# A change to a kernel

A Trainium2 kernel in Tile. Each change is traced through the code before it is run; then its result is given, and at the end why.

## The inputs

The reference program's inputs, by name, type and shape:

~~~text
x: float32 [4, 256, 64, 64]
L0_conv_smooth_w: float32 [256, 256, 3, 3]
L0_conv_smooth_b: float32 [256]
L0_conv_gn1_w: float32 [256]
L0_conv_gn1_b: float32 [256]
L0_conv_g_w: float32 [128, 256]
L0_conv_g_b: float32 [128]
L0_conv_theta_w: float32 [128, 256]
L0_conv_theta_b: float32 [128]
L0_conv_phi_w: float32 [128, 256]
L0_conv_phi_b: float32 [128]
L0_conv_w_w: float32 [256, 128]
L0_conv_w_b: float32 [256]
L0_conv_gn2_w: float32 [256]
L0_conv_gn2_b: float32 [256]
L1_conv_g_norm: float32 [1, 256, 1, 1]
L1_conv_w_qkv: float32 [384, 256]
L1_conv_w_out: float32 [256, 128]
L1_conv_b_out: float32 [256]
L1_conv_g_out: float32 [1, 256, 1, 1]
L2_conv_Wd1: float32 [8, 256]
L2_conv_bd1: float32 [8]
L2_conv_Wd2: float32 [2304, 8]
L2_conv_bd2: float32 [2304]
L2_conv_Wp1: float32 [8, 256]
L2_conv_bp1: float32 [8]
L2_conv_Wp2: float32 [65536, 8]
L2_conv_bp2: float32 [65536]
L2_conv_bias: float32 [256]
L3_conv_experts: float32 [4, 256, 256, 1, 1]
L3_conv_w1: float32 [64, 256]
L3_conv_w2: float32 [4, 64]
~~~

## The kernel

This version passes the check below. Parts that the changes do not touch are left out, as marked.

~~~python
from contextlib import ExitStack
import concourse.bass as bass
import concourse.tile as tile
from concourse import mybir
from concourse.masks import make_identity
from concourse._compat import with_exitstack
F32 = mybir.dt.float32
AF = mybir.ActivationFunctionType
ALU = mybir.AluOpType
AX = mybir.AxisListType
P = 128
NH = 2
HW = 64
N = HW * HW
# ... lines 15 to 18 left out
R = 8
# ... lines 20 to 25 left out
IY, IX = HW // MY, HW // MX
# ... lines 27 to 34 left out
class Chain:
# ... lines 36 to 47 left out
    def pending(self):
        while self.due:
# ... lines 50 to 56 left out
    def steps(self):
        credit = 0.0
        for part in (self.layers, self.pending()):
            for n in part:
# ... lines 61 to 68 left out
                while credit >= 1:
# ... lines 70 to 73 left out
def conv_preact_fast(ctx: ExitStack, tc: tile.TileContext, guard, x, wc, wtpg, ww, wqkv, wout, w1cat, wd2,
# ... lines 75 to 197 left out
    def filter_down(rows):
        for h in range(NH):
# ... lines 200 to 202 left out
            elif rows == (5,):
                nc.scalar.copy(u1[:, 5, h], w[2])
            elif rows == (1, 2):
                ends, mid = k4("ends")[:, 0:3 * NH * P], k4("mid")[:, 0:3 * NH * P]
                nc.scalar.mul(mid, w[1], 1 / 6)
                tt(ends, w[0], w[2], ALU.add)
                stt(u1[:, 1, h], ends, -1 / 6, mid, ALU.mult, ALU.subtract)
                stt(u1[:, 2, h], ends, -1 / 6, mid, ALU.mult, ALU.add)
            else:
                far, mid = k4("far")[:, 0:3 * NH * P], k4("mid2")[:, 0:3 * NH * P]
                nc.scalar.mul(far, w[2], 1 / 6)
                nc.scalar.mul(mid, w[1], 1 / 12)
                stt(far, w[0], 1 / 24, far, ALU.mult, ALU.add)
                tt(u1[:, 3, h], far, mid, ALU.add)
                tt(u1[:, 4, h], far, mid, ALU.subtract)
# ... lines 218 to 220 left out
    def filter_across(a):
        ends = u1[:, a].rearrange("p h (j o) -> p h j o", j=3)
        s, mid = (t.rearrange("p (h o) -> p h o", h=NH)
                  for t in (wk.tile([P, 512], F32, tag="inv", name="ends2"), k2("middle") if a == 4 else junk()))
# ... lines 225 to 229 left out
        nc.scalar.mul(mid, ends[:, :, 1], 0.5)
        tt(s, ends[:, :, 0], ends[:, :, 2], ALU.add)
        stt(both[0], s, 0.5, mid, ALU.mult, ALU.add)
        stt(both[1], s, 0.5, mid, ALU.mult, ALU.subtract)
# ... lines 234 to 236 left out
    def filters_across(w):
# ... lines 238 to 244 left out
        for a in range(TY):
            t = loaded[a]
            f = big[:, a % 2, n:n + (TX - 2) * NH * NH * P].rearrange("p (k h o) -> p k h o", k=TX - 2, h=NH)
            first, mid, last = (t[:, :, j, :] for j in range(3))
            for op, *args in ((tt, f[:, 0], first, last, ALU.add), (tt, f[:, 1], f[:, 0], mid, ALU.subtract),
                              (tt, f[:, 0], f[:, 0], mid, ALU.add), (stt, f[:, 2], last, 4.0, first, ALU.mult, ALU.add),
                              (stt, f[:, 3], mid, -2.0, f[:, 2], ALU.mult, ALU.add),
                              (stt, f[:, 2], mid, 2.0, f[:, 2], ALU.mult, ALU.add)):
# ... lines 253 to 364 left out
    def down(a, image, A, T, prior=None):
# ... lines 366 to 372 left out
        if a == 1:
            return [(stt, o[:, h], rows_of(k, h), -4.0, rows_of(k + 2, h), mul, add)
                    for h in range(NH) for o, k in ((A, 2), (T, 1))] + [(tt, A[:, h], A[:, h], T[:, h], add) for h in range(NH)]
        if a == 3:
            return [(tt, o[:, h], rows_of(k + 2, h), rows_of(k, h), sub) for h in range(NH) for o, k in ((A, 2), (T, 1))] + [
                (stt, A[:, h], T[:, h], 2.0, A[:, h], mul, add) for h in range(NH)]
        return [(stt, A[:, h], T[:, h], -2.0 if a == 2 else -4.0, prior[:, h], mul, add) for h in range(NH)]
    def down_plain(a, to, prior=None):
# ... lines 381 to 424 left out
    def joiner(st, factor=None):
# ... lines 426 to 433 left out
        def products(a, k, v, u):
# ... lines 435 to 446 left out
        def joined(a, k, ps):
            for oh in range(NH):
# ... lines 449 to 455 left out
                elif k == 2:
                    tt(even, one[oh], p, ALU.add)
                    tt(odd, one[oh], p, ALU.subtract)
                elif k == 0:
# ... lines 460 to 484 left out
        return products, joined, row_products, rows_joined, operations, stats
    def planar_joiner(st):
# ... lines 487 to 502 left out
        def products(a, pair, v, u):
# ... lines 504 to 515 left out
        def joined(a, pair, ps, end):
# ... lines 517 to 524 left out
            elif not end:
# ... lines 526 to 538 left out
        return products, joined, rows_joined, operations, stats, sums_of, lambda: joined_moments(st, sums, minus)
# ... lines 540 to 575 left out
    def normed_relu(b, st, hops=0):
# ... lines 577 to 583 left out
        def piece(c, h):
            cols = bass.ts(c, CH)
            if b > 0:
                tiles = bass.ts(c, IY // 4)
                for k in range(MY):
                    nc.scalar.activation(
                        image[:, h, tiles, k, :].rearrange("p i (t j) -> p i j t", j=MX),
                        outs[:, h, k].rearrange("p j (i t) -> p i j t", t=IX)[:, tiles], AF.Relu,
# ... lines 592 to 599 left out
    def convolve(w, b, pace):
# ... lines 601 to 607 left out
        products, joined, rows_joined, joining, stats, sums_of, moments = planar_joiner(st)
        rest, begun = [], []
# ... lines 610 to 613 left out
        def some(n):
            for _ in range(min(n, len(rest))):
                op, *args = rest.pop(0)
                op(*args)
                owe(1.22)
        def multiply(a, pair, v, u, after):
            ps = products(a, pair, v, u)
# ... lines 621 to 623 left out
        def join(a, pair, ps):
            dst = joined(a, pair, ps, False)
            owe(1.4)
            if pair == (3, 4):
                if a == 5:
                    some(len(rest))
                w.later(1, lambda: joined(a, pair, ps, True))
                owe(2.7)
            elif pair == (1, 2):
                pass
            elif a == 4:
                for oh in range(NH):
                    rest.extend(joining(a, oh, dst[oh]))
                for j in range(4):
                    w.later(1 + j, lambda: some(3))
# ... lines 639 to 643 left out
            elif a == 2:
                for oh in range(NH):
                    rest.extend(joining(a, oh, dst[oh]))
                for j in range(3):
                    w.later(1 + j, lambda: some(2))
            else:
                some(len(rest))
# ... lines 651 to 679 left out
    def convolve_first(w):
# ... lines 681 to 690 left out
        products, joined, row_products, rows_joined, _, stats = joiner(st)
# ... lines 692 to 707 left out
        last = [(a, k, products(a, k, v, f)) for a, k, v, f in across_all(2, ra)]
        for row, rows in ((3, rc), (4, rb)):
# ... lines 710 to 714 left out
            for i, (a, k, v, f) in enumerate(this):
                if i + 1 < TX1:
                    t = joined(*last[i + 1])
                this[i] = (a, k, products(a, k, v, f))
# ... lines 719 to 721 left out
            last = this
        y3 = row_products(5, ra)
        for i in range(1, TX1):
            t = joined(*last[i])
# ... lines 726 to 731 left out
        for oh in range(NH):
# ... lines 733 to 782 left out
    def attend(b):
# ... lines 784 to 894 left out
        for i in range(NQ * NM):
# ... lines 896 to 911 left out
            elif m == 1:
                tt(tot, probs[i - 1], probs[i], ALU.add)
            elif m > 1:
# ... lines 915 to 1019 left out
    def linear_attention(w, b, big, qT, k4, st, sh, sums):
# ... lines 1021 to 1101 left out
        last = None
        for c in range(NC):
# ... lines 1104 to 1107 left out
            elif b + 2 < B and c % 2 == 0:
# ... lines 1109 to 1115 left out
            if last is not None:
                context(c - 1, *last)
            if c + 1 < NC:
                xt = tokens(rinv, banks)
            last = this
        yield 1
        context(NC - 1, *last)
# ... lines 1123 to 1137 left out
        cmT = k2("cmT")[:, 0:P]
        tt(cmT, pe[:, 0:P], avg32, ALU.mult)
        yield None
        pw = bank("ps_w2")
        nc.tensor.matmul(pw[:, 0:NH * P], cmT, wout_s, start=True, stop=True)
        w2 = k2("w2")[:, 0:NH * P]
        stt(w2, pw[:, 0:NH * P], HD * float(HD) ** -0.5, bo_s, ALU.mult, ALU.add)
        w.settle()
        yield None
        st = stats_tile()
        def outputs(c):
            zr = sp.tile([P, 4], F32, name="zr", bufs=3)
            banks = []
            for s in range(2):
                ps = bank("ps_o").rearrange("p (j o) -> p j o", j=2)
                for j in range(2):
                    nc.tensor.matmul(ps[:, j, :], qT[:, bass.ts(4 * c + 2 * s + j, P)], w2, start=True, stop=True)
                for j in range(2):
                    nc.scalar.activation(junk()[:, 0:NH * P], ps[:, j, :], AF.Square, accum_out=zr[:, 2 * s + j:2 * s + j + 1])
                banks.append(ps)
            return zr, banks
        def root(zr):
            nc.vector.tensor_scalar(zr, zr, 1e-24, None, ALU.max)
            rsqrt(zr, zr)
        def scaled(zr, banks):
            z = k4("z").rearrange("p (j o) -> p j o", j=4)
            if alone:
                for j in range(4):
                    src = banks[j // 2][:, j % 2, :]
                    if j < 3:
                        nc.scalar.activation(z[:, j, :], src, AF.Copy, scale=zr[:, j:j + 1])
                    else:
                        nc.vector.tensor_scalar(z[:, j, :], src, zr[:, j:j + 1], None, ALU.mult)
                return z
            tt(z[:, 0:2, :], banks[0], zr[:, 0:2].unsqueeze(2).to_broadcast([P, 2, NH * P]), ALU.mult)
            for j in (2, 3):
                nc.scalar.activation(z[:, j, :], banks[1][:, j - 2, :], AF.Copy, scale=zr[:, j:j + 1])
            return z
        def added(c, z, halves=range(NH)):
            cols = bass.ts(c, 512)
            for h in halves:
                pt = bank("ps_zt")
                for j in range(4):
                    nc.tensor.transpose(pt[:, bass.ts(j, P)], z[:, j, bass.ts(h, P)], ident)
                stt(big[:, h, cols], pt, gains[:, 1, h:h + 1], big[:, h, cols], ALU.mult, ALU.add)
                nc.vector.bn_stats(st[:, h, c, :], big[:, h, cols])
        if alone:
            this, last = outputs(0), None
            root(this[0])
            for c in range(NC):
                after = outputs(c + 1) if c + 1 < NC else None
                if after is not None:
                    root(after[0])
                z = scaled(*this)
                if last is not None:
                    added(c - 1, last)
                this, last = after, z
                w.settle()
                if c in (2, 4):
                    w.fill(1)
                yield 1
            warm(2)
            added(NC - 1, last)
            w.fill(3)
            return st
        last = None
        for c in range(NC):
            zb = outputs(c)
            root(zb[0])
            yield 0.65
            if last is not None:
                added(c - 1, last)
            last = scaled(*zb)
            w.settle()
            if c in (2, 4):
                w.fill(1)
            yield 0.65
        yield 1
        added(NC - 1, last)
        return st
# ... lines 1218 to 1225 stand in the diff
        while left:
            best = None
            for engine in free:
                ready = []
                for j in left:
                    name, on, us, after, rank, emit, takes, frees = j
                    if on == engine and all(a in ends for a in after) and len(spare) >= takes:
                        at = [ends[a][1] + (0.2 if ends[a][0] != on else 0.0) for a in after]
                        ready.append((max([free[on]] + at + sorted(spare)[:takes]), rank, j))
                if ready:
                    first = min(r[0] for r in ready)
                    pick = min((r for r in ready if r[0] <= first + 0.05), key=lambda r: r[1])
                    if best is None or pick[0] < best[0]:
                        best = pick
            start, _, (name, on, us, after, rank, emit, takes, frees) = best
            left.remove(best[2])
            emit()
            free[on] = start + us
            ends[name] = on, free[on]
            spare = sorted(spare)[takes:] + [free[on] + 0.1] * len(frees)
    def generated(w, b, big, k4, st, sh, diag):
        if diag is not None:
            diag, diag_all = diag
        if diag is None:
            yield None
        mv, gm, rstd = yield from group_finish(st, avg8, 1e-5, sh, (), (0, 0) if diag is None else (0, 1))
        if diag is not None:
            w.fill(1)
        pivot = sp.tile([P, NH], F32, name="pivot", bufs=1)
        tt(pivot, sh, mv[:, :, 0], ALU.subtract)
        nb = norm_bias(gm, rstd, sh)
        off = sp.tile([P, NH], F32, name="off")
        tt(off, gm, sh, ALU.subtract)
        w1n = sp.tile([P, NH, HP], F32, name="w1n", bufs=1)
        tt(w1n, w1_s, rstd.unsqueeze(2).to_broadcast([P, NH, HP]), ALU.mult)
        hs = sp.tile([HT * HP, NC3], F32, name="hs", bufs=1)
        nc.gpsimd.memset(hs, 0.0)
        yield None
        pb1 = bank("ps_b1")
        for t in range(HT):
            for h in range(NH):
                nc.tensor.matmul(pb1[bass.ts(t, HP), 0:1], w1n[:, h, :], off[:, h:h + 1], start=(h == 0), stop=(h == NH - 1))
        b1n = sp.tile([HT * HP, 1], F32, name="b1n", bufs=1)
        tt(b1n, b1_s, pb1[0:HT * HP, 0:1], ALU.subtract)
        pk = k2("pk")
        nc.sync.dma_start(out=pk, in_=bp2)
        def load_wp2(j):
            t = pool4("wp2").rearrange("p (r o) -> p r o", r=2)
            nc.sync.dma_start(out=t, in_=wp2[:, bass.ts(j, 2), :])
            return t
        if diag is not None:
            slices = [load_wp2(j) for j in range(R // 2)]
        def hidden(g):
            blocks = list(range(g * HT, min((g + 1) * HT, N // 512)))
            ps = bank("ps_h")
            for h in range(NH):
                for t, c in enumerate(blocks):
                    nc.tensor.matmul(ps[bass.ts(t, HP), :], w1n[:, h, :], big[:, h, bass.ts(c, 512)],
                                     start=(h == 0), stop=(h == NH - 1))
            rows = slice(0, len(blocks) * HP)
            nc.scalar.activation(junk()[rows, :], ps[rows, :], AF.Relu, bias=b1n[rows, :], accum_out=hs[rows, g:g + 1])
        for c in range(N // 512):
            if c < NC3:
                hidden(c)
            h, q = c % 2, c // 2
            normed = xin[:, h, bass.ts(q, CH // HW), :], big[:, h, bass.ts(q, CH)].rearrange("p (y x) -> p y x", x=HW)
            if diag is not None and (h == 1 or q > 1):
                nc.vector.tensor_scalar(*normed, rstd[:, h:h + 1], nb[:, h:h + 1], ALU.mult, ALU.add)
            else:
                nc.scalar.activation(*normed, AF.Identity, bias=nb[:, h:h + 1], scale=rstd[:, h:h + 1])
            if c == NC3 and diag is None:
                w.settle()
                w.fill(1)
            yield 0.5
        pooled = sp.tile([HT * HP, 1], F32, name="pooled", bufs=1)
        nc.vector.tensor_reduce(pooled, hs, AX.X, ALU.add)
        pd = sp.tile([HT * HP, 2 * R], F32, name="pd", bufs=1)
        nc.vector.tensor_scalar(pd, same, pooled, 1.0 / N, ALU.mult, ALU.mult)
        yield 1
        ppl = bank("ps_pool")
        nc.tensor.matmul(ppl[:, 0:2 * R], ones[0:HT * HP, :], pd, start=True, stop=True)
        w.fill(3 if diag is None else 1)
# ... lines 1308 to 1318 left out
        if diag is not None:
# ... lines 1320 to 1339 left out
        def pointwise_added(c, res):
# ... lines 1341 to 1343 left out
                                               accum_out=sums[:, 0, oh, c:c + 1])
            def squares():
                for oh in range(NH):
                    nc.scalar.activation(junk(), big[:, oh, cols], AF.Square, bias=pivot[:, oh:oh + 1],
                                         accum_out=sums[:, 1, oh, c:c + 1])
            if diag is None:
                w.later(1, squares)
            else:
                squares()
        def taps(i, some=TAPS, over=slice(0, CH // HW)):
            c, h = PARTS[i]
            dst = dw[i].rearrange("p (y x) -> p y x", x=HW)[:, over, :]
            for ty, tx in some:
                dx = tx - 1
                x0, x1 = max(0, -dx), min(HW, HW - dx)
                k = h * 9 + 3 * ty + tx
                y = c * rows + ty
                stt(dst[:, :, x0:x1], xp[:, h, y + over.start:y + over.stop, x0 + dx:x1 + dx], dk[:, k:k + 1],
                    dst[:, :, x0:x1], ALU.mult, ALU.add)
                yield 0.66
        def mix_kernel(slices, js):
            for j in js:
                stt(pk, slices[j // 2][:, j % 2, :], pb[:, R + j:R + j + 1], pk, ALU.mult, ALU.add)
        dw = {}
        def in_order(mine):
            dw[mine[0]] = centre(mine[0])
            slices = [load_wp2(0), load_wp2(1)]
            for n, i in enumerate(mine):
                if n + 1 < len(mine):
                    dw[mine[n + 1]] = centre(mine[n + 1])
                for wait in taps(i):
                    yield wait * (EASED if n > 1 and b < B - 2 else 1)
                if n == 0:
                    for j in range(R):
                        mix_kernel(slices, [j])
                        if j % 2 == 1 and j // 2 + 2 < R // 2:
                            slices.append(load_wp2(j // 2 + 2))
                        yield 0.35
                c, h = PARTS[i]
                if h == NH - 1:
                    d = [dw[2 * c + h] for h in range(NH)]
                    for s in range(2):
                        w.later(1 + s, lambda c=c, s=s, d=d: pointwise(c, s, d))
            yield 2
            yield from w.pending()
        def halves_of_three():
            yield from w.pending()
            scaled_taps = [diag_rest[:, bass.ts(n, 512)] for n in range(TAP_TILES)]
            tiles, banks, wide = {}, {}, 63 / 64
            jobs, chain = [], []
            def job(name, engine, us, after, rank, emit, takes=0, frees=()):
                jobs.append((name, engine, us, after, rank, emit, takes, frees))
            def pixels(t):
                return t.rearrange("p (y x) -> p y x", x=HW)
            def half_tile(k, h):
                if (k // 2, h) not in tiles:
                    tiles[k // 2, h] = k4("dw")
                return tiles[k // 2, h][:, bass.ts(k % 2, 512)]
            def shifted(k, h, ty, dx):
                x0, x1 = max(0, -dx), min(HW, HW - dx)
                return x0, x1, xp[:, h, k * RB + ty:(k + 1) * RB + ty, x0 + dx:x1 + dx]
            def weight(h, t):
                return dk[:, h * 9 + 3 * t[0] + t[1]:h * 9 + 3 * t[0] + t[1] + 1]
            def middle(k, h, bank_of):
                if bank_of:
                    banks[k, h] = bank("ps_acc")
                nc.scalar.activation(pixels(banks[k, h] if bank_of else half_tile(k, h)), xin[:, h, bass.ts(k, RB), :],
                                     AF.Copy, scale=weight(h, (1, 1)))
            def on_vector(k, h, some):
                acc = banks[k, h]
                for t in some:
                    x0, x1, src = shifted(k, h, t[0], t[1] - 1)
                    to = half_tile(k, h) if t == ENDING[-1] else acc
                    stt(pixels(to)[:, :, x0:x1], src, weight(h, t), pixels(acc)[:, :, x0:x1], ALU.mult, ALU.add)
                if to is not acc:
                    del banks[k, h]
            def scaled_tap(k, h, t, n):
                x0, x1, src = shifted(k, h, t[0], t[1] - 1)
                nc.scalar.activation(pixels(scaled_taps[n])[:, :, x0:x1], src, AF.Copy, scale=weight(h, t))
            def on_pool(k, h, t, n):
# ... lines 1424 to 1436 stand in the diff
                for ty, tx in some:
                    nc.scalar.activation(diag[:, 3 * ty + tx, :], ident, AF.Copy, scale=weight(1, (ty, tx)))
            def mixing(j):
                first, last = j == 0, j == R - 1
                if first:
                    banks["pk"] = bank("ps_pk")
                acc = banks["pk"]
                stt(pk if last else acc, slices[j // 2][:, j % 2, :], pb[:, R + j:R + j + 1], pk if first else acc,
                    ALU.mult, ALU.add)
                if last:
                    del banks["pk"]
            def point(k, oh):
                ps = banks[k, "out", oh] = bank("ps_pw")
# ... lines 1450 to 1458 stand in the diff
                                               ALU.add, accum_out=sums[:, 0, oh, k:k + 1])
            def square(k, oh):
                nc.scalar.activation(junk(), big[:, oh, bass.ts(k, 512)], AF.Square, bias=pivot[:, oh:oh + 1],
                                     accum_out=sums[:, 1, oh, k:k + 1])
            for j in range(R):
                job(("mix", j), E.DVE, 0.65, [("mix", j - 1)] if j else [], -5, lambda j=j: mixing(j),
                    j == 0, ["mix"] if j == R - 1 else [])
            for n in range(3):
                job(("diag", n), E.Activation, 0.97, [], -0.85 + 0.25 * n, lambda n=n: diagonals(ALL[3 * n:3 * n + 3]))
            late = len(w.unsettled)
            for n, f in enumerate(w.unsettled):
                job(("late", n), E.Activation, 0.66, [], 4 + 1.5 * n, f, 0, ["late"])
# ... lines 1471 to 1487 stand in the diff
                    job(("qm", x), E.Activation, 0.66, [], rank - 0.9, lambda x=x: middle(*x, False))
                    for i, t in enumerate(ENDING):
                        n = len(chain)
                        job(("qt", x, i), E.Activation, 0.64, [chain[n - TAP_TILES]] if n >= TAP_TILES else [], rank - 0.9 + 0.1 * i,
                            lambda x=x, t=t, n=n: scaled_tap(*x, t, n % TAP_TILES))
                        job(("q", x, i), E.Pool, 1.32, [("qt", x, i), ("qm", x)] + chain[-1:], rank,
                            lambda x=x, t=t, n=n: on_pool(*x, t, n % TAP_TILES))
                        chain.append(("q", x, i))
                    done[x] = ("q", x, 7)
            for k in range(N // 512):
                rank = max(HALVES.index((k, h)) for h in range(NH))
                for oh in range(NH):
                    job(("out", k, oh), E.PE, 1.72, [done[k, h] for h in range(NH)] + [("mix", R - 1)] + [("out", k, 0)] * oh, rank - 0.5,
                        lambda k=k, oh=oh: point(k, oh), 1)
                    job(("sum", k, oh), E.DVE, 0.65, [("out", k, oh)], rank - 1.2, lambda k=k, oh=oh: added(k, oh), 0, ["out"])
                    job(("sq", k, oh), E.Activation, 0.85, [("sum", k, oh)], rank + 1.5, lambda k=k, oh=oh: square(k, oh))
            emit_by_start(jobs, {E.PE: 0.5, E.Activation: 0.1, E.DVE: 0.0, E.Pool: 0.0}, 8 - late)
        if diag is None:
            yield from in_order(range(len(PARTS)))
        else:
            yield from halves_of_three()
        sh2 = sp.tile([P, NH], F32, name="sh2")
        tt(sh2, sh, vec_s[:, V_L2B, :], ALU.add)
        return st, sh2
    def mixed(w, b, big, k4, st, sh, held):
        ex = []
        for j in range(NE // 2):
            ex.append(pool4("ex").rearrange("p (k o) -> p k o", k=2))
            nc.sync.dma_start(out=ex[j], in_=experts[:, bass.ts(j, 2), :])
        alone = held is None and b == B - 1
        if alone:
            w.fill(1)
        mv, gm, rstd = yield from group_finish(st, avg8, 1e-5, sh, (), (0, 1) if alone else (0, 0))
        if alone:
            warm(2)
        off = sp.tile([P, NH], F32, name="off")
        tt(off, gm, sh, ALU.subtract)
        pool = sp.tile([P, NH], F32, name="rpool", bufs=1)
        tt(pool, mv[:, :, 0], gm, ALU.subtract)
        tt(pool, pool, rstd, ALU.mult)
        yield None
        ph = bank("ps_hid")
        for h in range(NH):
            nc.tensor.matmul(ph[0:EH, 0:1], rw1_s[:, h, :], pool[:, h:h + 1], start=(h == 0), stop=(h == NH - 1))
        hid = sp.tile([EH, 1], F32, name="hid", bufs=1)
        nc.vector.tensor_scalar(hid, ph[0:EH, 0:1], 0.0, None, ALU.max)
        hb = k2("hb")[0:EH, 0:P]
        nc.vector.tensor_scalar(hb, ones[0:EH, :], hid, None, ALU.mult)
        yield None
        if alone:
            warm(1)
        pl = bank("ps_log")
        nc.tensor.matmul(pl[:, 0:NE], hb, rw2_s, start=True, stop=True)
        nm = sp.tile([P, 1], F32, name="lnm", bufs=1)
        nc.vector.tensor_reduce(nm, pl[:, 0:NE], AX.X, ALU.max, negate=True)
        al = sp.tile([P, NE], F32, name="al", bufs=1)
        asum = sp.tile([P, 1], F32, name="asum", bufs=1)
        nc.scalar.activation(al, pl[:, 0:NE], AF.Exp, bias=nm, accum_out=asum)
        nc.vector.reciprocal(asum, asum)
        nc.vector.tensor_scalar(al, al, asum, None, ALU.mult)
        w.fill(3)
        scales = sp.tile([P, NH, NE], F32, name="scales", bufs=1)
        for h in range(NH):
            nc.vector.tensor_scalar(scales[:, h, :], al, rstd[:, h:h + 1], None, ALU.mult)
        mix = k2("wm").rearrange("p (h o) -> p h o", h=NH)
        wm = []
        for h in range(NH):
            wm.append(mix[:, h, :] if held is None else filter_tile("wmh")[:, 0, :])
            for j in range(NE):
                e = ex[j // 2].rearrange("p k (h o) -> p k h o", h=NH)[:, j % 2, h, :]
                if j == 0:
                    nc.vector.tensor_scalar(wm[h], e, scales[:, h, 0:1], None, ALU.mult)
                else:
                    stt(wm[h], e, scales[:, h, j:j + 1], wm[h], ALU.mult, ALU.add)
                if j % 2 == 1:
                    yield 0.6
            tt(wm[h][:, bass.ts(h, P)], wm[h][:, bass.ts(h, P)], ident, ALU.add)
        yield 0.5
        b3 = sp.tile([P, NH], F32, name="b3", bufs=1)
        def bias():
# ... lines 1568 to 1603 left out
        for i, (c, oh) in enumerate(pieces):
# ... lines 1605 to 1610 left out
    def tail(b, big, qT, k4=k4, diag=None, xs_in=None, held=None):
        def layers(w):
            st, sh, sums = yield from nonlocal_out(w, b, big, k4, xs_in)
            st = yield from linear_attention(w, b, big, qT, k4, st, sh, sums)
            st, sh = yield from generated(w, b, big, k4, st, sh if sums is None else sh[0], diag)
            if b + 2 < B:
                load_x(b + 2)
            elif b + 2 == B:
# ... lines 1619 to 1639 left out
    E = mybir.EngineType
    with tc.manual_schedule(engines={E.PE, E.Activation, E.DVE, E.Pool, E.SP}):
        run(Chain(convolve_first).steps())
        run(project(first=True))
        for b in range(B - 1):
# ... lines 1645 to 1650 left out
            while next(attention, False):
# ... lines 1652 to 1655 left out
        diag = tpg[:, NH, 0:9 * P].rearrange("p (k q) -> p k q", k=9), tpg[:, NH, :]
        attention = attend(B - 1)
        run(Chain(tail(B - 2, big, qT, held=held), 1.14).steps(), attention)
        end = Chain(tail(B - 1, tpg[:, 0:NH, :], tpg[:, NH, :], in_turns(spare, k4), diag, x_cols), held=held)
        last = end.steps()
        while next(attention, False):
            pass
        next(last)
# ... lines 1664 to 1666 left out
        run(last)
# ... lines 1668 to 1838 left out
        for oh in range(NH):
# ... lines 1840 to 1887 left out
        for oh in range(NH):
# ... lines 1889 to 2132 left out
def _laid_out(i):
    import numpy as np
    def halves(v):
        return v.reshape(NH, P).T
# ... lines 2137 to 2142 left out
    return {
# ... lines 2144 to 2146 left out
        "ww": i["L0_conv_w_w"].T,
        "wqkv": i["L1_conv_w_qkv"].reshape(3 * HID, NH, P).transpose(2, 1, 0),
        "wout": i["L1_conv_w_out"].T,
# ... lines 2150 to 2156 left out
        "rw2": i["L3_conv_w2"].T,
# ... lines 2158 to 2181 left out
~~~

## The check

Each version is built for the chip and then run in the instruction-level simulator with its race detector on. The run must end, and the outputs must be finite and agree with the reference within bounds. A version can fail by a data race, a semaphore race, a deadlock, NaN or inf, wrong values, a read of memory that it has not written, or a refusal by the build. The simulator fills memory that was never written with NaN and refuses most reads of bytes that still belong to an earlier tile. Tile gives a tile its slot at its first write; tiles of one tag take their slots in the order in which the code first writes them, while other ready work may be reordered; a deadlock over slots is found when the kernel is built. The race detector takes semaphore waits and drains, with what follows from them, as order. Queue order serves between TensorE's matmuls and transposes, except in the row-tile case below; on another engine it does not order a compute instruction's write after an earlier compute instruction's read, whatever the distance. It also counts as data races, when nothing orders them, two engines on one PSUM bank and 32-partition quadrant, reads included; two matmuls from different row tiles of one tiling mode into one bank and quadrant; and two Pool instructions in which different Q7 cores both read or both write the same 16 partitions, the cores being counted from each operand's start partition. A wait on an engine's compute instruction covers its earlier compute instructions. Most reads of SBUF or PSUM bytes last written under another tensor's name are refused, padding included.

## Change 1, to the kernel above

~~~diff
--- before.py
+++ after.py
@@ -1218,8 +1218,10 @@
     TAPS = [(i, j) for i in range(3) for j in range(3) if (i, j) != (1, 1)]
     ENDING = [t for t in TAPS if t[1] != 1] + [(0, 1), (2, 1)]
     ALL = [(1, 1)] + ENDING
-    SHARES = ("VQQVQVQQ", "TTVTVTVV")
-    HALVES = [(1, 0)] + [(k, h) for k in range(N // 512) for h in range(NH) if (k, h) != (1, 0)]
+    ON_POOL = ((0, 0), (1, 1), (2, 0), (4, 1), (6, 0))
+    ON_TENSOR = {(0, 1): 1, (3, 1): 7, (5, 1): 9, (6, 1): 9, (7, 1): 9}
+    HALVES = [(0, 0), (3, 0), (1, 0), (3, 1), (7, 0), (5, 0), (0, 1), (6, 0), (6, 1), (2, 1), (2, 0), (4, 0), (1, 1), (5, 1),
+              (7, 1), (4, 1)]
     TAP_TILES = 5
     def emit_by_start(jobs, free, banks):
         ends, spare, left = {}, [0.0] * banks, list(jobs)
@@ -1424,13 +1426,13 @@
                 x0, x1, _ = shifted(k, h, t[0], t[1] - 1)
                 acc = pixels(half_tile(k, h))[:, :, x0:x1]
                 nc.gpsimd.tensor_tensor(acc, acc, pixels(scaled_taps[n])[:, :, x0:x1], ALU.add)
-            def on_tensor(k, h, some):
+            def on_tensor(k, h, some, last):
                 if some[0] == ALL[0]:
                     banks[k, h] = bank("ps_dw")
                 for t in some:
                     x0, x1, src = shifted(k, h, t[0], t[1] - 1)
                     nc.tensor.matmul(pixels(banks[k, h])[:, :, x0:x1], diag[:, 3 * t[0] + t[1], :], src,
-                                     start=(t == ALL[0]), stop=(t == ALL[-1]))
+                                     start=(t == ALL[0]), stop=(t == last))
             def taken(k, h):
                 nc.scalar.copy(half_tile(k, h), banks.pop((k, h)))
             def diagonals(some):
@@ -1450,9 +1452,6 @@
                 for h in range(NH):
                     nc.tensor.matmul(ps, pk[:, h * NH * P + oh * P:h * NH * P + (oh + 1) * P],
                                      tiles[k // 2, h][:, bass.ts(k % 2, 512)], start=(h == 0), stop=(h == NH - 1))
-                if k % 2 == 1 and oh == NH - 1:
-                    for h in range(NH):
-                        del tiles[k // 2, h]
             def added(k, oh):
                 cols = bass.ts(k, 512)
                 nc.vector.scalar_tensor_tensor(big[:, oh, cols], banks.pop((k, "out", oh)), 1.0, big[:, oh, cols], ALU.mult,
@@ -1471,17 +1470,27 @@
             w.unsettled = []
             done = {}
             for rank, (k, h) in enumerate(HALVES):
-                x, whose = (k, h), SHARES[h][k]
-                if whose == "V":
-                    job(("mid", x), E.Activation, 0.66, [], rank - 1.5, lambda x=x: middle(*x, True), 1)
-                    for i in range(4):
-                        job(("v", x, i), E.DVE, 1.4, [("v", x, i - 1) if i else ("mid", x)], rank,
-                            lambda x=x, i=i: on_vector(*x, ENDING[2 * i:2 * i + 2]), 0, ["v"] if i == 3 else [])
-                    done[x] = ("v", x, 3)
-                elif whose == "T":
+                x = (k, h)
+                products = ON_TENSOR.get(x, 0)
+                if x not in ON_POOL and products < 9:
+                    if products:
+                        last = ("t", x, 0)
+                        job(last, E.PE, 0.857 * products, [("diag", i) for i in range(-(-products // 3))], rank - 2,
+                            lambda x=x, n=products: on_tensor(*x, ALL[:n], ALL[n - 1]), 1)
+                    else:
+                        last = ("mid", x)
+                        job(last, E.Activation, 0.66, [], rank - 1.5, lambda x=x: middle(*x, True), 1)
+                    rest = ALL[max(1, products):]
+                    while rest:
+                        name, some, rest = ("v", x, len(rest)), rest[:2], rest[2:]
+                        job(name, E.DVE, 0.74 * len(some), [last], rank, lambda x=x, some=some: on_vector(*x, some), 0,
+                            [] if rest else ["v"])
+                        last = name
+                    done[x] = last
+                elif x not in ON_POOL:
                     for i in range(3):
                         job(("t", x, i), E.PE, 2.57, [("diag", i)] + [("t", x, i - 1)] * (i > 0), rank,
-                            lambda x=x, i=i: on_tensor(*x, ALL[3 * i:3 * i + 3]), i == 0)
+                            lambda x=x, i=i: on_tensor(*x, ALL[3 * i:3 * i + 3], ALL[-1]), i == 0)
                     job(("taken", x), E.Activation, 0.6, [("t", x, 2)], rank - 1.5, lambda x=x: taken(*x), 0, ["t"])
                     done[x] = ("taken", x)
                 else:
~~~

### Trace

1. The diff, hunk by hunk.
   - Hunk 1 replaces `SHARES` by `ON_POOL` and `ON_TENSOR`, and gives `HALVES` a hand-written order of 16 pairs.
   - Hunk 2 gives `on_tensor` a `last` argument for `stop`; it touches the `ps_dw` banks.
   - Hunk 3 drops `del tiles[k // 2, h]` in `point`; it touches the "dw" tiles.
   - Hunk 4 rewrites the job lists: a half may start on TensorE and finish on VectorE in one PSUM bank. Job names, bank counts (`takes`, `frees`) and `done` change.

2. Are all 16 halves covered? h=0 lists k = 0, 3, 1, 7, 5, 6, 2, 4. h=1 lists k = 3, 0, 6, 2, 1, 5, 7, 4. Each appears once, so `HALVES.index((k, h))` finds every pair and `done[k, h]` is set for each. Five halves go to Pool, as in the old string `"VQQVQVQQ"` with its five Q. Three go wholly to TensorE: (5,1), (6,1), (7,1). Two are split: (0,1) with 1 product, (3,1) with 7. Six start from `middle` in a bank.

3. Tap coverage. `ALL` is (1,1) plus the 8 of `ENDING`.
   - With `products` 0, `rest = ALL[max(1, 0):]` gives the 8 taps in four pairs; the centre is written by `middle(*x, True)`.
   - With 1, TensorE does `ALL[:1]` and VectorE the same 8.
   - With 7, TensorE does `ALL[:7]` and VectorE one pair, (0,1) and (2,1).
   No tap is lost or doubled.

4. The line `name, some, rest = ("v", x, len(rest)), rest[:2], rest[2:]` evaluates its right side first. The names for x are lengths 8, 6, 4, 2, all distinct, each depending on the previous `last`. On the final trip `rest` is empty, so frees is `["v"]`, once. `lambda x=x, some=some` and `n=products` bind values at definition, so late rebinding does no harm.

5. Accumulation flags. For (0,1): `t == ALL[0]` gives start, and `t == last` with last = `ALL[0]` gives stop on the same matmul. For (3,1), start is on the first and stop on the seventh. The start product has dx = 0, hence x0, x1 = 0, 64 and writes all 512 columns of the bank. Later clipped taps add where the bits are set. The full halves pass `ALL[-1]`, as the old code hard-wired.

6. VectorE continuing in a bank that TensorE wrote: `stt(pixels(to)..., src, weight, pixels(acc)..., mult, add)`. Its tensor inputs are `src` in SBUF and `acc` in PSUM, one PSUM tensor input, with fp32 output. The Trainium skill's PSUM page allows at most one tensor input from PSUM and a 4-byte write; both hold. VectorE never needs the written bits, since it reads and rewrites data, and TensorE does not return to that bank in the group. The job depends on `("t", x, 0)`, so it is emitted after, and Tile orders the two engines on the bank. That closes the collision question.

7. Is the half tile fully written before `point` reads it? `to` becomes `half_tile(k, h)` only at `ENDING[-1]`, which is (2,1): dx = 0, all 64 columns. It comes last in every VectorE list, and then `del banks[k, h]` runs. In earlier trips `to is acc`, so nothing is deleted. `taken` copies the full bank. The Pool path starts with a full-width `middle(*x, False)`.

8. Diagonals. Only h = 1 appears in `ON_TENSOR`, matching `weight(1, ...)` in `diagonals`. One product needs `ALL[0]`, built by ("diag", 0); `-(-1 // 3)` = 1 job. Seven need `-(-7 // 3)` = 3 jobs, so all nine are ready. No diagonal is read before its writer.

9. Can `emit_by_start` run dry and hit `None`? Banks are taken by mid, t, out and mix. Each taker has a freeing chain needing no further bank: mid or split t → v jobs; full t → taken; out → sum; mix → mix 7. A split t takes 1 and its last v frees 1. No taker starves for good. Emission thus respects the bank count, and each bank's readers precede its reuse in code order.

10. Pool chain. Ranks are (0,0) 0, (6,0) 7, (2,0) 10, (1,1) 12, (4,1) 15: 40 taps. `chain[n - TAP_TILES]` guards each of the five scaled tiles; tap n = 5 waits for Pool tap 0. This is emitted after its reader, and Tile makes the write wait. The adjacent tap tile and half are different columns. Both operands and output start at partition 0, so the Pool cores keep their own partitions.

11. The removed `del`. With the new order k = 3 completes at rank 3 but k = 2 at rank 10; the old deletion after k = 3 would have lost a tile still needed. Without it, `half_tile` always returns the same tile, so `point(2, oh)` finds it. Wrong values do not arise here.

12. How many "dw" tiles are live? By rank, first writes go to (0,0), (1,0), (1,1), (3,0), (2,0), (0,1), then (3,1) at rank 8 and (2,1) at rank 13. Pair 1 is done near rank 10 and pair 0 near 12. So about seven, perhaps all eight, are live. `emit_by_start` counts banks, not these tiles; fewer slots would be a deadlock over slots. The supply is `in_turns(spare, k4)`, whose definition and bufs are left out.

13. Did the old order need fewer? Its `qm` jobs have an empty `after` list, and five Q halves at k = 1, 2, 4, 6, 7 touch all four h = 0 pairs; ScalarE can run them early when it waits for Pool. The "t" halves at k = 0, 1, 3, 5 run ahead as well. The old peak was probably six or seven, so the growth is small. The printed lines do not show a shortage.

14. Weighing. Arithmetic, flags, names, bank counts and dependencies close. The riskiest new access is VectorE updating a bank that TensorE started, closed by the job dependency `[last]` and Tile's ordering. The remaining risk is slots of "dw" at build, undecided by printed lines. The forecast is a pass, with deadlock as the alternative.

Verdict before the run: it passes the check (chance of passing: 72 in 100).

### Result

The version passed the check. It also gave the right result on a Trainium2 chip.

## Why change 1 passed

A near version read memory that it had not written, or went out of bounds:

~~~text
RuntimeError: Attempt to read data for sbuf tensor dw_15527 (id: 2025) accessed memory that's potentially conflicting with
  - z_15099 (line 83, id: 1975)
~~~

From that version to this one:

~~~diff
--- before.py
+++ after.py
@@ -1453,7 +1453,4 @@
                     nc.tensor.matmul(ps, pk[:, h * NH * P + oh * P:h * NH * P + (oh + 1) * P],
                                      tiles[k // 2, h][:, bass.ts(k % 2, 512)], start=(h == 0), stop=(h == NH - 1))
-                if k % 2 == 1 and oh == NH - 1:
-                    for h in range(NH):
-                        del tiles[k // 2, h]
             def added(k, oh):
                 cols = bass.ts(k, 512)
~~~

The easiest place to break is the dictionary of depthwise tiles. `half_tile` allocates only under `if (k // 2, h) not in tiles`, so two values of k share a tile, and a deleted entry makes the next call return a new tile.

In the near version `point` ran `del tiles[k // 2, h]` once k was odd and oh was the last. That is sound when the odd k finishes after its even partner. The new `HALVES` breaks this: k = 3 has its halves at ranks 1 and 3, k = 2 at ranks 9 and 10; k = 5 ends at rank 13, k = 4 at 15.

A Pool half starts with the ("qm", x) job, `middle(*x, False)`, whose after list is empty, so it can be emitted before the deletion. `on_pool` calls `half_tile` again later and would then add into a new, unwritten tile. The near run's message fits: a read of `dw_15527` met bytes of `z_15099`. The likely pair is k = 2 and 3, with half (2, 0); the message does not name it.

Without the `del`, every later `half_tile` call and `point` meet the tile first written. The rule, that a new tile must be written before it is read, comes from the check.

The trace in hindsight. Step 11 decided it: it set k = 3 at rank 3 against k = 2 at rank 10 and saw that the old deletion "would have lost a tile still needed", which the near run bears out. It did not name the early ("qm", x) write, nor the k = 4 and 5 pair, where k = 5 ends at rank 13 and k = 4 at 15.

Step 14 called the VectorE update of a TensorE bank the riskiest access; the near version's failure lay in the deletion.

Step 12's doubt about "dw" slots rested on `in_turns` and its bufs, which are left out; the pass settles that this build finds slots. Step 13's peak of "six or seven" was a guess.

To carry over. When a change reorders work over tiles cached in a dictionary, check every deletion against the new order and against writers that may be emitted early: a later lookup after the deletion silently gets a new, unwritten tile.
